# A change to a kernel

A Trainium2 kernel in raw Bass. Each change is traced through the code before it is run; then its result is given, and at the end why.

## The inputs

From the reference program:

~~~python
kernel_name = 'mk_conv_seq_d1_conv_nchw128_3d322e'
~~~

The reference program's inputs, by name, type and shape:

~~~text
x: float32 [32, 128, 56, 56]
L0_conv_w1: float32 [128, 128, 3, 3]
L0_conv_alpha1: float32 [1]
L0_conv_gamma1: float32 [128]
L0_conv_beta1: float32 [128]
L0_conv_w2: float32 [128, 128, 3, 3]
L0_conv_alpha2: float32 [1]
L0_conv_gamma2: float32 [128]
L0_conv_beta2: float32 [128]
~~~

## The kernel

This version passes the check below. Parts that the changes do not touch are left out, as marked.

~~~python
from contextlib import ExitStack
import concourse.bass as bass
import numpy as np
from concourse import mybir
F32 = mybir.dt.float32
F32R = mybir.dt.float32r
BF16 = mybir.dt.bfloat16
ALU = mybir.AluOpType
ACT = mybir.ActivationFunctionType
BN_EPS = 1e-5
Q_MIN, Q_MAX = -4.0, 3.0
ROUND = 12582912.0
SCALE = 24.0
SLOTS = 10
XBUFS = 7
ARENA_XBUFS = 6
KEPT = 4
HALVED = 2
def residual_block(nc, x, w1, alpha1, gamma1, beta1, w2, alpha2, gamma2, beta2, out):
    IMAGES, C, H, W = x.shape
    TAPS = w1.shape[2] * w1.shape[3]
    PIX = H * W
    GROUPS = 2
    G_TILES = 5
    TILES = GROUPS * G_TILES
    WINO = 4 * TILES
    N = TILES * W
    CHUNKS = [(40, 48), (48, 56)]
    NC = len(CHUNKS)
    PITCH = W + 1
    N_RUN = TILES * PITCH
    N_SIZE = (N_RUN + 7) // 8 * 8
    LEAD = 1
    M = 6
    PAIRS = M // 2
    QUAD = 4
    M_BANK = [2, 4, 6, 0, 4, 6]
    CHUNK_BANK = [2, 3]
    D_ROWS = H - WINO + 1
    D_PLANE = LEAD + D_ROWS * PITCH + 1
    P_PLANE = (LEAD + 2 * TILES * PITCH + 7) // 8 * 8
    D_SIZE = (D_PLANE + 7) // 8 * 8
    RELU_PARTS = [(WINO - 1, H), (0, WINO - 1)]
    NR = len(RELU_PARTS)
    SUMS = TAPS + 12
    WEIGHTS = TAPS + 15
    M_WEIGHT = [12, 15, 18, 21, 9, 6]
    NSQ = 3
    SUM_COLS = 4 + NC + 4
    COLS = SUM_COLS + NSQ
    SPILL = IMAGES - SLOTS
    STEPS = 2 * IMAGES
    AHEAD = 3
    PADS = 2 * (2 * PAIRS + 2) + 2
    LSQ_G = float(np.float32(1.0) / np.sqrt(np.float32(float(C * C * TAPS) * Q_MAX)))
    assert C == 128 and CHUNKS[0][0] == WINO and CHUNKS[-1][1] == H and SLOTS % 2 == 0 and SPILL % 2 == 0
    xi = x.rearrange("b c h w -> b c (h w)")
    oi = out.rearrange("b c h w -> b c (h w)")
    y1_dram = nc.dram_tensor("conv1_spill", (SPILL, C, PIX), F32, kind="Internal").ap()
    y2_dram = nc.dram_tensor("conv2_spill", (SPILL, C, PIX), F32, kind="Internal").ap()
    with ExitStack() as ctx:
        def sb(name, shape, dt):
            return ctx.enter_context(nc.sbuf_tensor(name, shape, dt))
        def sem(name):
            return ctx.enter_context(nc.semaphore(name))
        slots = sb("slots", [C, SLOTS, W + PIX], F32)
        AT_W, AT_D = 0, PIX
        AT_QP = AT_D + 2 * D_SIZE + 2 * N_SIZE
        AT_V = AT_QP + 6 * N
        AT_P = AT_V + M * N
        TEMPS = AT_P + 2 * PAIRS * P_PLANE
        XBUF_AT = [AT_W, AT_QP + 6 * N - PIX, AT_V, AT_D, AT_P, TEMPS - PIX]
# ... lines 73 to 77 left out
        def placed(name, n, dt, start):
            return nc.alloc_sbuf_tensor_at(name, [C, n], dt, offset=base + start * 4)
# ... lines 80 to 82 left out
        wT = [w1T, nc.alloc_sbuf_tensor_at("w2T", [C, WEIGHTS, C], F32R, offset=w2_base)]
# ... lines 84 to 89 left out
        m1, m3 = (placed(name, N_RUN, F32, AT_D + 2 * D_SIZE + k * N_SIZE) for k, name in enumerate(("m1", "m3")))
        d1, s1 = (placed(name, N_RUN, F32, TEMPS + k * N_SIZE) for k, name in enumerate(("d1", "s1")))
# ... lines 92 to 105 left out
        psum = ctx.enter_context(nc.psum_tensor("conv_psum", [C, 8, 512], F32))
# ... lines 107 to 136 left out
        m_done = sem("m_done")
        outer_done = sem("outer_done")
        outer_rows_ready = sem("outer_rows_ready")
        m_copied = sem("m_copied")
        sums_ready = sem("sums_ready")
        rows_ready = sem("rows_ready")
        chunk_done = sem("chunk_done")
        evac_done = sem("evac_done")
# ... lines 145 to 155 left out
        SR = 6
        RR = 4
        OR = 4
        OD = 2
        def slot(p, r0=0, r1=H):
            a, b = (r0 + 1) * W, (r1 + 1) * W
            if isinstance(p, int):
                return slots[:, p % SLOTS, a:b]
            return slots[:, bass.ds(p % SLOTS, 1), a:b].rearrange("c s n -> c (s n)")
        def every_fourth(p, r0):
            return slot(p, 0, WINO).rearrange("c (g r four w) -> c g r four w", g=GROUPS, four=4, w=W)[:, :, :, r0, :]
        def outer_two(p):
            rows = slot(p, 0, WINO).rearrange("c (r four w) -> c r four w", four=4, w=W)
            return rows[:, :, 0:4:3, :]
        def two_of_four(p, r0, first):
            rows = slot(p, r0, r0 + WINO).rearrange("c (r n) -> c r n", n=4 * W)
            return rows[:, :, first * W:(first + 2) * W]
        def dram_image(t, i):
            if isinstance(i, int):
                return t[i]
            return t[bass.ds(i, 1)].rearrange("b c n -> c (b n)")
        def rows_of(ap):
            return ap.rearrange("c (r w) -> c r w", w=W)
        def window(plane, r0, r1):
            at = LEAD + r0 * PITCH
            return plane[:, at:at + (r1 - r0) * PITCH].rearrange("c (r w) -> c r w", w=PITCH)[:, :, 0:W]
        def run_length(rows):
            return (rows * PITCH - 1 + 1) // 2 * 2
        def run(plane, r0, r1, shift):
            at = LEAD + r0 * PITCH + shift
            return plane[:, at:at + run_length(r1 - r0)]
        def bank_run(bank, rows):
            return psum[:, bank, 0:run_length(rows)]
        def bank_rows(bank, rows):
            at = bank * 512 - min(bank, 1)
            flat = psum.rearrange("c b n -> c (b n)")[:, at:at + rows * PITCH]
            col = min(bank, 1)
            return flat.rearrange("c (r w) -> c r w", w=PITCH)[:, :, col:col + W]
        def group_rows(bank):
            return psum[:, bank:bank + GROUPS, 0:G_TILES * PITCH].rearrange("c g (r w) -> c g r w", w=PITCH)[:, :, :, 0:W]
        G_RUN = run_length(G_TILES)
        def group_runs(bank):
            return psum[:, bank:bank + GROUPS, 0:G_RUN]
        def grouped(ap):
            return ap.rearrange("c (g n) -> c g n", g=GROUPS)[:, :, 0:G_RUN]
        def rows_in_group(ap, grp):
            return ap[:, grp * G_TILES * PITCH:(grp + 1) * G_TILES * PITCH].rearrange(
                "c (r w) -> c r w", w=PITCH)[:, :, 0:W]
        def pair_window(half, k):
            return window(v_plane[half][k], 0, 2 * TILES)
        def pair_rows(k):
            return rows_of(v_rows[:, 2 * k * N:2 * (k + 1) * N])
        W_LOTS = [[(0, 8), (8, 9), (9, 17), (17, SUMS)], [(0, 8), (8, 16), (16, SUMS)]]
        W_BANK = [[0, 1, 4, 5], [2, 3, 0]]
        EXPLICIT = 10
        TAKES = 6
        def w_bank(k, h):
            return psum[:, W_BANK[k][h], :].bitcast(BF16)
        def clip_taps(k):
            return nc.vector.tensor_scalar(w_raw[k], w_raw[k], tiny[:, 2 + k:3 + k], Q_MAX, ALU.mult, ALU.min)
        def round_taps(k):
            return nc.vector.tensor_scalar(w_raw[k], w_raw[k], Q_MIN, ROUND, ALU.max, ALU.add)
        def integer_taps(k):
            return nc.vector.tensor_scalar(w_int[k][:, 0:TAPS * C].rearrange("o (t c) -> o c t", t=TAPS),
                                           w_raw[k].rearrange("o (c t) -> o c t", t=TAPS),
                                           ROUND, None, ALU.subtract)
        SUM_OPS = 6
        def sum_taps(k, n):
            g0, g1, g2 = (w_int[k][:, kh * 3 * C:(kh + 1) * 3 * C] for kh in range(3))
            a, b, c, d = (w_int[k][:, (TAPS + 3 * j) * C:(TAPS + 3 * j + 3) * C] for j in range(4))
            out, in0, scalar, in1 = ((b, g2, 1.0, g0), (d, g2, 4.0, g0), (a, g1, 1.0, b), (b, g1, -1.0, b),
                                     (c, g1, 2.0, d), (d, g1, -2.0, d))[n]
            return nc.vector.scalar_tensor_tensor(out=out, in0=in0, scalar=scalar, in1=in1, op0=ALU.mult, op1=ALU.add)
        TURN = SLOTS - KEPT
        FINAL = ([(2 * SPILL + q, (2 * SPILL + q) % IMAGES, None) for q in range(TURN)]
                 + [(2 * SPILL + k % TURN, (SPILL + k) % IMAGES, k) for k in range(SPILL)]
                 + [(2 * SPILL + q, (2 * SPILL + q) % IMAGES, None) for q in range(TURN, SLOTS)])
        def parts_of(j):
            return [(0, H)] if j < IMAGES - HALVED else [(0, H // 2), (H // 2, H)]
        PARTS_BEFORE = [sum(len(parts_of(i)) for i in range(j)) for j in range(IMAGES + 1)]
        def stored(j):
            return out_stored[j % XBUFS], 16 * sum(len(parts_of(i)) for i in range(j % XBUFS, j + 1, XBUFS))
        block = ctx.enter_context(nc.Block())
        @block.sync
        def _(sp):
            def squared_through(g):
                sp.wait_ge(squared, g * NSQ + (NSQ + 1))
# ... lines 243 to 246 left out
            top = (WINO - 1) * W
            sp.dma_start(slot(0, WINO - 1, H), xi[0, :, top:PIX]).then_inc(x0_rest_landed, 16)
            sp.dma_start(slot(0, 0, WINO - 1), xi[0, :, 0:top]).then_inc(x0_top_landed, 16)
            sp.dma_start(slot(1), xi[1]).then_inc(x_landed[1], 16)
            sp.dma_start(w_raw[1], w2.rearrange("o c a b -> o (c a b)")).then_inc(w_landed[1], 16)
            sp.dma_start(slot(2), xi[2]).then_inc(x_landed[0], 16)
            def phase1_load(m, b, old=None, lot=None):
                sp.wait_ge(qp_ready, (m - 2) * 2 + 2)
                if isinstance(m, int) and m == SLOTS - 2:
                    sp.wait_ge(wT_ready, TAKES)
                if isinstance(m, int) and m == SLOTS - 1:
                    sp.wait_ge(w_int_ready[1], 1)
                if old is not None:
                    squared_through(old)
                    sp.wait_ge(y1_stored[b], lot * 16 + 16)
                sp.dma_start(slot(m), dram_image(xi, m)).then_inc(x_landed[b], 16)
            def phase1_store(k, b, lot):
                squared_through(k)
                if not (isinstance(lot, int) and lot == 0):
                    sp.wait_ge(y1_stored[b], lot * 16)
                sp.dma_start(dram_image(y1_dram, k), slot(k)).then_inc(y1_stored[b], 16)
            FIRST = SLOTS - AHEAD
            for k in range(FIRST):
# ... lines 270 to 281 left out
            def phase2_load(m, b, old, lot):
                sp.wait_ge(relu_ready, (m - 2) * NR + NR)
                squared_through(old + IMAGES)
                sp.wait_ge(y2_stored[b], lot * 16 + 16)
                sp.dma_start(slot(m + SPILL), dram_image(y1_dram, old)).then_inc(y1_landed[b], 16)
            def phase2_store(k, b, lot):
                squared_through(k + IMAGES)
                if not (isinstance(lot, int) and lot == 0):
                    sp.wait_ge(y2_stored[b], lot * 16)
                sp.dma_start(dram_image(y2_dram, k), slot(k + SPILL)).then_inc(y2_stored[b], 16)
            for k in range(FIRST):
                phase2_store(k, k % 2, k // 2)
# ... lines 294 to 301 left out
            def load_residual(j):
                sp.dma_start(xbuf[j % XBUFS], xi[FINAL[j][1]]).then_inc(res_landed[j % XBUFS], 16)
            def load_y2(j):
                sp.wait_ge(*stored(j - TURN))
                sp.dma_start(slot(FINAL[j][0]), y2_dram[FINAL[j][2]]).then_inc(y2_landed[j % XBUFS], 16)
            sp.wait_ge(m_done, IMAGES * QUAD + 1)
            load_residual(0)
            sp.wait_ge(v_ready, STEPS * PAIRS)
            load_residual(1)
            for k in range(PAIRS):
                sp.wait_ge(lo_ready[k], STEPS)
            load_residual(2)
            sp.wait_ge(chunk_done, STEPS * NC)
            sp.wait_ge(sums_ready, STEPS * SR - 2)
            load_residual(3)
            sp.wait_ge(m_done, STEPS * QUAD)
            load_residual(4)
            for b in range(2):
                sp.wait_ge(y2_stored[b], 16 * (SPILL // 2))
            sp.wait_ge(outer_done, STEPS * OD)
            load_residual(5)
            load_residual(6)
# ... lines 324 to 332 left out
        def _(pool):
# ... lines 334 to 345 left out
            def lo_of_pair(g, k):
                pool.wait_ge(hi_ready[k], g + 1)
                nc.gpsimd.tensor_tensor(pair_window(1, k), pair_rows(k), pair_window(0, k).bitcast(F32),
                                        ALU.subtract).then_inc(lo_ready[k], 1)
            pool.wait_ge(half_ready, 1)
            for k in range(2):
# ... lines 352 to 361 left out
        def _(act):
            for k, v in enumerate((gamma1, beta1, gamma2, beta2)):
                act.dma_start(gb[:, k:k + 1], v.rearrange("(c n) -> c n", n=1)).then_inc(small_landed, 16)
            def take(k, h, first, end, plane, scale):
                n = end - first
                nc.scalar.activation(wT[k][:, first:end, :],
                                     w_bank(k, h)[:, plane * C:(plane + n) * C].rearrange("c (t o) -> c t o", o=C),
                                     ACT.Copy, scale=scale).then_inc(wT_ready, 1)
            def take_w1():
                act.wait_ge(transposed, 1)
                take(0, 0, 0, 8, 0, SCALE)
                act.wait_ge(transposed, 2)
                take(0, 1, 8, 9, 0, SCALE)
                take(0, 0, 9, 12, 0, SCALE / 4)
                act.wait_ge(transposed, 3)
                take(0, 2, 12, 18, 0, -SCALE / 6)
                take(0, 2, 18, 20, 6, SCALE / 24)
                act.wait_ge(transposed, 4)
                take(0, 3, 20, 24, 0, SCALE / 24)
            def take_w2(h):
                act.wait_ge(transposed, len(W_LOTS[0]) + h + 1)
                if h == 0:
                    take(1, 0, 0, 8, 0, SCALE)
                    take(1, 0, 9, 12, 0, SCALE / 4)
                if h == 1:
                    take(1, 1, 8, 9, 0, SCALE)
                    take(1, 1, 12, 18, 1, -SCALE / 6)
                    take(1, 1, 18, 19, 7, SCALE / 24)
                if h == 2:
                    take(1, 2, 19, 24, 0, SCALE / 24)
            def hi_pair(g, k):
                act.wait_ge(v_ready, g * PAIRS + (k + 1))
                if not (isinstance(g, int) and g == 0):
                    if k < 2:
                        act.wait_ge(m_done, g * QUAD + (2 * k + 2 - QUAD))
                    else:
                        act.wait_ge(outer_done, g * OD)
                nc.scalar.copy(pair_window(0, k), pair_rows(k)).then_inc(hi_ready[k], 1)
            def hi_direct(g, p):
                if not (isinstance(g, int) and g == 0):
                    act.wait_ge(chunk_done, g * NC)
                nc.scalar.copy(window(d_plane[0], 0, D_ROWS),
                               rows_of(slot(p + SLOTS, WINO - 1))).then_inc(direct_hi_ready, 1)
            def take_m(g, j):
                if not (isinstance(g, int) and g == 0):
                    act.wait_ge(sums_ready, g * SR + (2 * j + 2 - SR))
                act.wait_ge(m_done, g * QUAD + (2 * j + 1))
                nc.scalar.copy(grouped((m1, m3)[j][:, :]), group_runs(M_BANK[2 * j])).then_inc(m_copied, 1)
            def take_chunk(g, p, b, j):
                r0, r1 = CHUNKS[j]
                col = 4 + j
                act.wait_ge(chunk_done, g * NC + (j + 1))
                nc.scalar.activation(rows_of(slot(p + SLOTS, r0, r1)), bank_rows(CHUNK_BANK[j], r1 - r0), ACT.Identity,
                                     accum_out=sums[b][:, col:col + 1]).then_inc(evac_done, 1)
            def square(g, p, b, phase, part, last=False):
                order = g * NSQ + (-1, 1, 2 if last else 3)[part]
                if part == 0 and isinstance(g, int) and g % IMAGES == 0:
                    order = g * NSQ
                if not (isinstance(order, int) and order == 0):
                    act.wait_ge(squared, order)
                if part == 0:
                    act.wait_ge(evac_done, g * NC + NC)
                    y, n = slot(p + 2 * SLOTS, WINO, H), (H - WINO) * W
                    into = squares[:, 0:n]
                elif part == 1:
                    act.wait_ge(rows_ready, g * RR + RR)
                    y, n = two_of_four(p + SLOTS, 0, 1), 2 * N
                    into = squares[:, 0:n].rearrange("c (r n) -> c r n", n=2 * W)
                else:
                    act.wait_ge(outer_rows_ready, g * OR + OR)
                    y, n = outer_two(p + SLOTS), 2 * N
                    into = squares[:, 0:n].rearrange("c (r two w) -> c r two w", two=2, w=W)
                col = SUM_COLS + part
                nc.scalar.activation(into, y, ACT.Square,
                                     bias=minus_shift[:, phase:phase + 1],
                                     accum_out=sums[b][:, col:col + 1]).then_inc(squared, 1)
            def relu(m, part):
                y = slot(m + SPILL, *RELU_PARTS[part])
                nc.scalar.activation(y, y, ACT.Relu, bias=affine[:, 0, 1:2],
                                     scale=affine[:, 0, 0:1]).then_inc(relu_ready, 1)
            def step(g, p, b, phase, first=False, last=False, input_ready=None, relu_next=None):
                take_m(g, 0)
                hi_pair(g, 2)
                if not last:
                    hi_pair(g + 1, 0)
                take_m(g, 1)
                if not first:
                    square(g - 1, p + (SLOTS - 1), 1 - b, phase, 2)
                if not last:
                    hi_pair(g + 1, 1)
                if relu_next is not None:
                    relu_next()
                if not last:
                    if not first:
                        act.wait_ge(totalled, g)
                    take_chunk(g + 1, p + 1, 1 - b, 0)
                square(g, p, b, phase, 1)
                if not last:
                    take_chunk(g + 1, p + 1, 1 - b, 1)
                    if input_ready is not None:
                        input_ready()
                        hi_direct(g + 2, p + 2)
                    square(g + 1, p + 1, 1 - b, phase, 0)
                if last:
                    square(g, p, b, phase, 2, last=True)
            def phase1(n, b, lot, **kind):
                def x_ready():
                    act.wait_ge(x_landed[b], lot * 16 + 16)
                step(n, n, b, 0, input_ready=x_ready, **kind)
# ... lines 471 to 474 left out
            hi_pair(0, 1)
            for j in range(NC):
                take_chunk(0, 0, 0, j)
            act.wait_ge(x_landed[1], 16)
            hi_direct(1, 1)
            act.wait_ge(shift_ready, 1)
            square(0, 0, 0, 0, 0)
            phase1(0, 0, 0, first=True)
            phase1(1, 1, 1)
            with act.Fori(1, (IMAGES - 2) // 2) as i:
# ... lines 485 to 488 left out
            for h in range(3):
                take_w2(h)
            def phase2(m, b, first=False, last=False, landed=None, more=True):
                def relu_next():
                    if landed is not None:
                        act.wait_ge(y1_landed[b], landed * 16)
                    for part in range(NR):
                        relu(m + 2, part)
                def relu_over():
                    act.wait_ge(relu_ready, m * NR + 3 * NR)
                step(m + IMAGES, m + SPILL, b, 1, first, last, relu_over if more else None,
                     relu_next if more else None)
# ... lines 501 to 526 left out
            for j, (p, image, _) in enumerate(FINAL):
                for n, (r0, r1) in enumerate(parts_of(j)):
# ... lines 529 to 533 left out
                    if j >= XBUFS and n == 0:
                        act.wait_ge(*stored(j - XBUFS))
                    act.dma_start(oi[image][:, r0 * W:r1 * W], z).then_inc(out_stored[j % XBUFS], 16)
        @block.vector
        def _(dve):
            steps = [0]
            def link(ins):
                steps[0] += 1
                ins.then_inc(dve_step, 1)
                dve.wait_ge(dve_step, steps[0])
# ... lines 544 to 552 left out
            link(nc.vector.tensor_tensor(alpha_squared[:, :], alpha[:, :], alpha[:, :], ALU.mult))
            def stt(out, in0, scalar, in1):
                return nc.vector.scalar_tensor_tensor(out=out, in0=in0, scalar=scalar, in1=in1,
                                                      op0=ALU.mult, op1=ALU.add)
            def at_least(semaphore, count):
                if not (isinstance(count, int) and count == 0):
                    dve.wait_ge(semaphore, count)
            def q_of(j, n=1):
                return q_rows[:, :].rearrange("c (i f) -> c i f", f=4 * W)[:, :, j * W:(j + n) * W]
            def p_of(j):
                return p_rows[:, :].rearrange("c (i f) -> c i f", f=2 * W)[:, :, j * W:(j + 1) * W]
            def make_front(g, p, between=None):
                v = [rows_of(v_rows[:, k * N:(k + 1) * N]) for k in range(M)]
                at_least(v_ready, g * PAIRS)
                stt(q_rows[:, :], slot(p, -1, WINO - 1), -4.0, slot(p, 1, WINO + 1)).then_inc(qp_ready, 1)
                dve.wait_ge(qp_ready, g * 2 + 1)
                at_least(lo_ready[0], g)
                nc.vector.tensor_tensor(v[0], q_of(2), q_of(1), ALU.add)
                nc.vector.tensor_tensor(v[1], q_of(2), q_of(1), ALU.subtract).then_inc(v_ready, 1)
                if between is not None:
                    between()
                nc.vector.tensor_tensor(p_rows[:, :].rearrange("c (i f) -> c i f", f=2 * W), two_of_four(p, 0, 2),
                                        two_of_four(p, 0, 0), ALU.subtract).then_inc(qp_ready, 1)
                dve.wait_ge(qp_ready, g * 2 + 2)
                at_least(lo_ready[1], g)
                stt(v[2], p_of(0), 2.0, p_of(1))
                stt(v[3], p_of(0), -2.0, p_of(1)).then_inc(v_ready, 1)
            def make_outer(g):
                at_least(lo_ready[2], g)
                both = v_rows[:, 4 * N:6 * N].rearrange("c (two r w) -> c r two w", two=2, w=W)
                q4 = q_rows[:, :].rearrange("c (i four w) -> c i four w", four=4, w=W)
                nc.vector.tensor_tensor(both, q4[:, :, 2:4, :], q4[:, :, 0:2, :], ALU.subtract).then_inc(v_ready, 1)
            def lo_direct(g, p):
                dve.wait_ge(direct_hi_ready, g + 1)
                nc.vector.tensor_tensor(window(d_plane[1], 0, D_ROWS), rows_of(slot(p, WINO - 1)),
                                        window(d_plane[0], 0, D_ROWS).bitcast(F32),
                                        ALU.subtract).then_inc(direct_lo_ready, 1)
            m2, m3_banks, m4 = (group_runs(M_BANK[k]) for k in (1, 2, 3))
            d, s = grouped(d1[:, :]), grouped(s1[:, :])
            def first_difference(g):
                at_least(outer_rows_ready, g * OR)
                dve.wait_ge(m_copied, g * 2 + 1)
                dve.wait_ge(m_done, g * QUAD + 2)
                nc.vector.tensor_tensor(d, grouped(m1[:, :]), m2, ALU.subtract).then_inc(sums_ready, 1)
                nc.vector.tensor_tensor(s, grouped(m1[:, :]), m2, ALU.add).then_inc(sums_ready, 1)
            def second_difference(g):
                dve.wait_ge(m_copied, g * 2 + 2)
                dve.wait_ge(m_done, g * QUAD + 4)
                nc.vector.tensor_tensor(m3_banks, grouped(m3[:, :]), m4, ALU.subtract).then_inc(sums_ready, 1)
                dve.wait_ge(sums_ready, g * SR + 3)
                nc.vector.tensor_tensor(m4, grouped(m3[:, :]), m4, ALU.add).then_inc(sums_ready, 1)
            def row(g, p, b, r, bank, scalar, in1, ready):
                for grp in range(GROUPS):
                    col = r + grp * (4 + NC)
                    in0 = psum[:, bank + grp, 0:G_TILES * PITCH].rearrange("c (r w) -> c r w", w=PITCH)[:, :, 0:W]
                    nc.vector.scalar_tensor_tensor(out=every_fourth(p, r)[:, grp, :, :], in0=in0, scalar=scalar,
                                                   in1=rows_in_group(in1, grp), op0=ALU.mult, op1=ALU.add,
                                                   accum_out=sums[b][:, col:col + 1]).then_inc(ready, 1)
            def inner_rows(g, p, b):
                row(g, p, b, 1, M_BANK[2], 2.0, d1, rows_ready)
                dve.wait_ge(sums_ready, g * SR + 4)
                row(g, p, b, 2, M_BANK[3], 4.0, s1, rows_ready)
                dve.wait_ge(rows_ready, g * RR + RR)
                stt(s, m4, 1.0, s).then_inc(sums_ready, 1)
                stt(d, m3_banks, 8.0, d).then_inc(sums_ready, 1)
            def outer_row(g, p, b, j):
                dve.wait_ge(outer_done, g * OD + (j + 1))
                dve.wait_ge(sums_ready, g * SR + (SR - 1 + j))
                row(g, p, b, (0, 3)[j], M_BANK[QUAD + j], 1.0, (s1, d1)[j], outer_rows_ready)
            def add_totals(g, b, phase, last=False):
                dve.wait_ge(squared, g * NSQ + (NSQ if last else NSQ + 1))
                at_least(totalled, g)
                nc.vector.tensor_tensor(totals[:, phase, :], totals[:, phase, :], sums[b][:, :],
                                        ALU.add).then_inc(totalled, 1)
            def find_shift(g, phase):
                dve.wait_ge(evac_done, g * NC + NC)
                link(nc.vector.reduce_sum(tiny[:, 13:14], sums[0][:, 4:4 + NC], mybir.AxisListType.X))
                nc.vector.tensor_scalar(minus_shift[:, phase:phase + 1], tiny[:, 13:14], -1.0 / ((H - WINO) * W), None,
                                        ALU.mult).then_inc(shift_ready, 1)
            def step(g, p, b, phase, first=False, last=False, input_ready=None):
                first_difference(g)
                second_difference(g)
                inner_rows(g, p, b)
                if not first and not last:
                    add_totals(g - 1, 1 - b, phase)
                if not last:
                    make_outer(g + 1)
                if input_ready is not None:
                    input_ready()
                    make_front(g + 2, p + 2, lambda: outer_row(g, p, b, 0))
                    lo_direct(g + 2, p + 2)
                else:
                    outer_row(g, p, b, 0)
                outer_row(g, p, b, 1)
                if last:
                    add_totals(g - 1, 1 - b, phase)
            def batchnorm_affine(phase):
# ... lines 650 to 655 left out
                link(nc.vector.reduce_sum(total, totals[:, phase, 0:SUM_COLS], mybir.AxisListType.X))
                link(nc.vector.tensor_scalar(off, total, 1.0 / n, minus_shift[:, phase:phase + 1], ALU.mult, ALU.add))
                link(nc.vector.tensor_scalar(t, off, off, None, ALU.mult))
                link(nc.vector.reduce_sum(squares_total, totals[:, phase, SUM_COLS:COLS], mybir.AxisListType.X))
                link(nc.vector.scalar_tensor_tensor(out=var, in0=squares_total, scalar=1.0 / n, in1=t,
                                                    op0=ALU.mult, op1=ALU.subtract))
                link(nc.vector.tensor_scalar(t, var, 0.0, alpha_squared[:, phase:phase + 1], ALU.max, ALU.mult))
                nc.vector.tensor_scalar(v, t, BN_EPS, None, ALU.add).then_inc(var_ready, 1)
                link(nc.vector.tensor_scalar(minus_mean, total, -1.0 / n, None, ALU.mult))
                dve.wait_ge(small_landed, 4 * 16)
# ... lines 666 to 671 left out
                nc.vector.tensor_scalar(affine[:, phase, 1:2], minus_mean, affine[:, phase, 0:1], be,
                                        ALU.mult, ALU.add).then_inc(affine_ready, 1)
            def phase1(n, b, lot, first=False):
                def x_ready():
                    dve.wait_ge(x_landed[b], lot * 16 + 16)
                step(n, n, b, 0, first, input_ready=x_ready)
# ... lines 678 to 714 left out
            batchnorm_affine(0)
            def phase2(m, b, first=False):
                def relu_over():
                    dve.wait_ge(relu_ready, m * NR + 3 * NR)
                step(m + IMAGES, m + SPILL, b, 1, first, input_ready=relu_over)
# ... lines 720 to 726 left out
            lo_direct(IMAGES + 1, SPILL + 1)
            phase2(0, 0, first=True)
            phase2(1, 1)
            with dve.Fori(1, (IMAGES - 2) // 2) as i:
                for b in range(2):
                    phase2(i * 2 + b, b)
            step(STEPS - 2, SPILL + IMAGES - 2, 0, 1)
            step(STEPS - 1, SPILL + IMAGES - 1, 1, 1, last=True)
            add_totals(STEPS - 1, 1, 1, last=True)
            batchnorm_affine(1)
            dve.wait_ge(affine_ready, 2)
            back = [0] * XBUFS
            for j, (p, _, spilled) in enumerate(FINAL):
                b = j % XBUFS
                dve.wait_ge(res_landed[b], 16 * (j // XBUFS + 1))
                if spilled is not None:
                    back[b] += 1
                    dve.wait_ge(y2_landed[b], 16 * back[b])
                for r0, r1 in parts_of(j):
                    z = slot(p, r0, r1)
                    nc.vector.scalar_tensor_tensor(out=z, in0=z, scalar=affine[:, 1, 0:1],
                                                   in1=xbuf[b][:, r0 * W:r1 * W],
                                                   op0=ALU.mult, op1=ALU.add).then_inc(added, 1)
        @block.tensor
        def _(pe):
            def transpose_lot(k, h):
                first, end = W_LOTS[k][h]
                for t in range(first, end):
                    last = nc.tensor.transpose(w_bank(k, h)[:, (t - first) * C:(t - first + 1) * C],
                                               w_int[k][:, t * C:(t + 1) * C], ident[:, :])
                last.then_inc(transposed, 1)
            def product(g, w, k):
                for grp in range(GROUPS):
                    for kw in range(3):
                        for half in range(2):
                            r0 = (k % 2) * TILES + grp * G_TILES
                            last = nc.tensor.matmul(bank_run(M_BANK[k] + grp, G_TILES),
                                                    w[:, M_WEIGHT[k] + kw, :],
                                                    run(v_plane[half][k // 2], r0, r0 + G_TILES, kw - 1),
                                                    start=(kw == 0 and half == 0),
                                                    stop=(kw == 2 and half == 1))
                return last
            def inner_products(g, w):
                first_step = isinstance(g, int) and g == 0
                for k in range(QUAD):
                    if k == 0:
                        pe.wait_ge(lo_ready[0], g + 1)
                        pe.wait_ge(evac_done, g * NC + NC)
                    if k == 2:
                        pe.wait_ge(lo_ready[1], g + 1)
                    if not first_step:
                        if k == 1:
                            pe.wait_ge(outer_rows_ready, g * OR - 2)
                        if k == 2:
                            pe.wait_ge(outer_rows_ready, g * OR)
                        if k == 3:
                            pe.wait_ge(sums_ready, g * SR)
                    product(g, w, k).then_inc(m_done, 1)
            def outer_products(g, w):
                pe.wait_ge(lo_ready[2], g + 1)
                for j in range(2):
                    pe.wait_ge(sums_ready, g * SR + (2, SR)[j])
                    product(g, w, QUAD + j).then_inc(outer_done, 1)
            taps = sorted(((kh, kw) for kh in range(3) for kw in range(3)), key=lambda t: t != (1, 1))
            def chunk(g, j, w):
                if j == 0:
                    pe.wait_ge(direct_lo_ready, g + 1)
                    if not (isinstance(g, int) and g % IMAGES == 0):
                        pe.wait_ge(m_copied, g * 2 - 1)
                for n, (kh, kw) in enumerate(taps):
                    r0 = CHUNKS[j][0] + kh - 1
                    r1 = min(H, CHUNKS[j][1] + kh - 1)
                    for half in range(2):
                        last = nc.tensor.matmul(bank_run(CHUNK_BANK[j], r1 - r0),
                                                w[:, kh * 3 + kw, :],
                                                run(d_plane[half], r0 - WINO + 1, r1 - WINO + 1, kw - 1),
                                                start=(n == 0 and half == 0), stop=(n == TAPS - 1 and half == 1))
                last.then_inc(chunk_done, 1)
            def chunks(g, w):
                for j in range(NC):
                    chunk(g, j, w)
            def convolve(g, w):
                inner_products(g, w)
                chunks(g + 1, w)
                outer_products(g, w)
            pe.wait_ge(ident_ready, 1)
            pe.wait_ge(w_int_ready[0], 1)
            transpose_lot(0, 0)
            transpose_lot(0, 1)
            pe.wait_ge(wT_ready, 2)
            pe.wait_ge(pads_ready, PADS)
            chunk(0, 0, wT[0])
            pe.wait_ge(w_int_ready[0], 2)
            transpose_lot(0, 2)
            transpose_lot(0, 3)
            chunk(0, 1, wT[0])
            pe.wait_ge(wT_ready, TAKES)
            convolve(0, wT[0])
            convolve(1, wT[0])
            with pe.Fori(1, IMAGES // 2 - 1) as i:
                for b in range(2):
                    convolve(i * 2 + b, wT[0])
            convolve(IMAGES - 2, wT[0])
            inner_products(IMAGES - 1, wT[0])
            outer_products(IMAGES - 1, wT[0])
            pe.wait_ge(w_int_ready[1], 2)
            pe.wait_ge(m_copied, IMAGES * 2 - 1)
            transpose_lot(1, 0)
            transpose_lot(1, 1)
            pe.wait_ge(sums_ready, IMAGES * SR)
            transpose_lot(1, 2)
            pe.wait_ge(wT_ready, 2 * TAKES)
            chunks(IMAGES, wT[1])
            with pe.Fori(IMAGES // 2, IMAGES - 1) as i:
                for b in range(2):
                    convolve(i * 2 + b, wT[1])
            convolve(STEPS - 2, wT[1])
            inner_products(STEPS - 1, wT[1])
            outer_products(STEPS - 1, wT[1])
_INS = ["x", "L0_conv_w1", "L0_conv_alpha1", "L0_conv_gamma1", "L0_conv_beta1",
        "L0_conv_w2", "L0_conv_alpha2", "L0_conv_gamma2", "L0_conv_beta2"]
def kernel(**inputs):
    import concourse.bacc as bacc
    from concourse.bass_utils import run_bass_kernel_spmd
    nc = bacc.Bacc("TRN2", target_bir_lowering=False, num_devices=1, dynamic_dma_scratch_size=1024)
    arrays, args = {}, []
    for name in _INS:
        a = np.ascontiguousarray(inputs[name])
        arrays[f"in_{name}"] = a
        args.append(nc.dram_tensor(f"in_{name}", a.shape, mybir.dt.from_np(a.dtype), kind="ExternalInput").ap())
    o = nc.dram_tensor("out", arrays["in_x"].shape, F32, kind="ExternalOutput").ap()
    residual_block(nc, *args, o)
    r = run_bass_kernel_spmd(nc, [arrays], core_ids=[0])
    return r.results[0]["out"]
~~~

## The check

Each version is built for the chip and then run in the instruction-level simulator with its race detector on. The run must end, and the outputs must be finite and agree with the reference within bounds. A version can fail by a data race, a semaphore race, a deadlock, NaN or inf, wrong values, a read of memory that it has not written, or a refusal by the build. The simulator fills memory that was never written with NaN and refuses most reads of bytes that still belong to an earlier tile.

## Change 1, to the kernel above

~~~diff
--- before.py
+++ after.py
@@ -34,8 +34,7 @@
     M = 6
     PAIRS = M // 2
     QUAD = 4
-    M_BANK = [2, 4, 6, 0, 4, 6]
-    CHUNK_BANK = [2, 3]
+    M_BANK = [[2, 4, 0, 6, 4, 2], [6, 4, 0, 2, 4, 6]]
     D_ROWS = H - WINO + 1
     D_PLANE = LEAD + D_ROWS * PITCH + 1
     P_PLANE = (LEAD + 2 * TILES * PITCH + 7) // 8 * 8
@@ -196,6 +195,8 @@
         G_RUN = run_length(G_TILES)
         def group_runs(bank):
             return psum[:, bank:bank + GROUPS, 0:G_RUN]
+        def chunk_bank(b, j):
+            return M_BANK[1 - b][0] + j
         def grouped(ap):
             return ap.rearrange("c (g n) -> c g n", g=GROUPS)[:, :, 0:G_RUN]
         def rows_in_group(ap, grp):
@@ -402,16 +403,16 @@
                     act.wait_ge(chunk_done, g * NC)
                 nc.scalar.copy(window(d_plane[0], 0, D_ROWS),
                                rows_of(slot(p + SLOTS, WINO - 1))).then_inc(direct_hi_ready, 1)
-            def take_m(g, j):
+            def take_m(g, b, j):
                 if not (isinstance(g, int) and g == 0):
                     act.wait_ge(sums_ready, g * SR + (2 * j + 2 - SR))
                 act.wait_ge(m_done, g * QUAD + (2 * j + 1))
-                nc.scalar.copy(grouped((m1, m3)[j][:, :]), group_runs(M_BANK[2 * j])).then_inc(m_copied, 1)
+                nc.scalar.copy(grouped((m1, m3)[j][:, :]), group_runs(M_BANK[b][2 * j])).then_inc(m_copied, 1)
             def take_chunk(g, p, b, j):
                 r0, r1 = CHUNKS[j]
                 col = 4 + j
                 act.wait_ge(chunk_done, g * NC + (j + 1))
-                nc.scalar.activation(rows_of(slot(p + SLOTS, r0, r1)), bank_rows(CHUNK_BANK[j], r1 - r0), ACT.Identity,
+                nc.scalar.activation(rows_of(slot(p + SLOTS, r0, r1)), bank_rows(chunk_bank(b, j), r1 - r0), ACT.Identity,
                                      accum_out=sums[b][:, col:col + 1]).then_inc(evac_done, 1)
             def square(g, p, b, phase, part, last=False):
                 order = g * NSQ + (-1, 1, 2 if last else 3)[part]
@@ -440,11 +441,11 @@
                 nc.scalar.activation(y, y, ACT.Relu, bias=affine[:, 0, 1:2],
                                      scale=affine[:, 0, 0:1]).then_inc(relu_ready, 1)
             def step(g, p, b, phase, first=False, last=False, input_ready=None, relu_next=None):
-                take_m(g, 0)
+                take_m(g, b, 0)
                 hi_pair(g, 2)
                 if not last:
                     hi_pair(g + 1, 0)
-                take_m(g, 1)
+                take_m(g, b, 1)
                 if not first:
                     square(g - 1, p + (SLOTS - 1), 1 - b, phase, 2)
                 if not last:
@@ -587,20 +588,20 @@
                 nc.vector.tensor_tensor(window(d_plane[1], 0, D_ROWS), rows_of(slot(p, WINO - 1)),
                                         window(d_plane[0], 0, D_ROWS).bitcast(F32),
                                         ALU.subtract).then_inc(direct_lo_ready, 1)
-            m2, m3_banks, m4 = (group_runs(M_BANK[k]) for k in (1, 2, 3))
+            m2, m3_banks, m4 = ([group_runs(M_BANK[b][k]) for b in range(2)] for k in (1, 2, 3))
             d, s = grouped(d1[:, :]), grouped(s1[:, :])
-            def first_difference(g):
+            def first_difference(g, b):
                 at_least(outer_rows_ready, g * OR)
                 dve.wait_ge(m_copied, g * 2 + 1)
                 dve.wait_ge(m_done, g * QUAD + 2)
-                nc.vector.tensor_tensor(d, grouped(m1[:, :]), m2, ALU.subtract).then_inc(sums_ready, 1)
-                nc.vector.tensor_tensor(s, grouped(m1[:, :]), m2, ALU.add).then_inc(sums_ready, 1)
-            def second_difference(g):
+                nc.vector.tensor_tensor(d, grouped(m1[:, :]), m2[b], ALU.subtract).then_inc(sums_ready, 1)
+                nc.vector.tensor_tensor(s, grouped(m1[:, :]), m2[b], ALU.add).then_inc(sums_ready, 1)
+            def second_difference(g, b):
                 dve.wait_ge(m_copied, g * 2 + 2)
                 dve.wait_ge(m_done, g * QUAD + 4)
-                nc.vector.tensor_tensor(m3_banks, grouped(m3[:, :]), m4, ALU.subtract).then_inc(sums_ready, 1)
+                nc.vector.tensor_tensor(m3_banks[b], grouped(m3[:, :]), m4[b], ALU.subtract).then_inc(sums_ready, 1)
                 dve.wait_ge(sums_ready, g * SR + 3)
-                nc.vector.tensor_tensor(m4, grouped(m3[:, :]), m4, ALU.add).then_inc(sums_ready, 1)
+                nc.vector.tensor_tensor(m4[b], grouped(m3[:, :]), m4[b], ALU.add).then_inc(sums_ready, 1)
             def row(g, p, b, r, bank, scalar, in1, ready):
                 for grp in range(GROUPS):
                     col = r + grp * (4 + NC)
@@ -609,16 +610,16 @@
                                                    in1=rows_in_group(in1, grp), op0=ALU.mult, op1=ALU.add,
                                                    accum_out=sums[b][:, col:col + 1]).then_inc(ready, 1)
             def inner_rows(g, p, b):
-                row(g, p, b, 1, M_BANK[2], 2.0, d1, rows_ready)
+                row(g, p, b, 1, M_BANK[b][2], 2.0, d1, rows_ready)
                 dve.wait_ge(sums_ready, g * SR + 4)
-                row(g, p, b, 2, M_BANK[3], 4.0, s1, rows_ready)
+                row(g, p, b, 2, M_BANK[b][3], 4.0, s1, rows_ready)
                 dve.wait_ge(rows_ready, g * RR + RR)
-                stt(s, m4, 1.0, s).then_inc(sums_ready, 1)
-                stt(d, m3_banks, 8.0, d).then_inc(sums_ready, 1)
+                stt(s, m4[b], 1.0, s).then_inc(sums_ready, 1)
+                stt(d, m3_banks[b], 8.0, d).then_inc(sums_ready, 1)
             def outer_row(g, p, b, j):
                 dve.wait_ge(outer_done, g * OD + (j + 1))
                 dve.wait_ge(sums_ready, g * SR + (SR - 1 + j))
-                row(g, p, b, (0, 3)[j], M_BANK[QUAD + j], 1.0, (s1, d1)[j], outer_rows_ready)
+                row(g, p, b, (0, 3)[j], M_BANK[b][QUAD + j], 1.0, (s1, d1)[j], outer_rows_ready)
             def add_totals(g, b, phase, last=False):
                 dve.wait_ge(squared, g * NSQ + (NSQ if last else NSQ + 1))
                 at_least(totalled, g)
@@ -630,8 +631,8 @@
                 nc.vector.tensor_scalar(minus_shift[:, phase:phase + 1], tiny[:, 13:14], -1.0 / ((H - WINO) * W), None,
                                         ALU.mult).then_inc(shift_ready, 1)
             def step(g, p, b, phase, first=False, last=False, input_ready=None):
-                first_difference(g)
-                second_difference(g)
+                first_difference(g, b)
+                second_difference(g, b)
                 inner_rows(g, p, b)
                 if not first and not last:
                     add_totals(g - 1, 1 - b, phase)
@@ -755,40 +756,45 @@
                     last = nc.tensor.transpose(w_bank(k, h)[:, (t - first) * C:(t - first + 1) * C],
                                                w_int[k][:, t * C:(t + 1) * C], ident[:, :])
                 last.then_inc(transposed, 1)
-            def product(g, w, k):
+            def product(g, b, w, k):
                 for grp in range(GROUPS):
                     for kw in range(3):
                         for half in range(2):
                             r0 = (k % 2) * TILES + grp * G_TILES
-                            last = nc.tensor.matmul(bank_run(M_BANK[k] + grp, G_TILES),
+                            last = nc.tensor.matmul(bank_run(M_BANK[b][k] + grp, G_TILES),
                                                     w[:, M_WEIGHT[k] + kw, :],
                                                     run(v_plane[half][k // 2], r0, r0 + G_TILES, kw - 1),
                                                     start=(kw == 0 and half == 0),
                                                     stop=(kw == 2 and half == 1))
                 return last
-            def inner_products(g, w):
+            def inner_products(g, b, w):
                 first_step = isinstance(g, int) and g == 0
                 for k in range(QUAD):
                     if k == 0:
                         pe.wait_ge(lo_ready[0], g + 1)
-                        pe.wait_ge(evac_done, g * NC + NC)
                     if k == 2:
                         pe.wait_ge(lo_ready[1], g + 1)
+                    if k == 3:
+                        pe.wait_ge(evac_done, g * NC + NC)
                     if not first_step:
+                        if k == 0:
+                            pe.wait_ge(sums_ready, g * SR)
                         if k == 1:
                             pe.wait_ge(outer_rows_ready, g * OR - 2)
-                        if k == 2:
+                        if k == 3:
                             pe.wait_ge(outer_rows_ready, g * OR)
-                        if k == 3:
-                            pe.wait_ge(sums_ready, g * SR)
-                    product(g, w, k).then_inc(m_done, 1)
-            def outer_products(g, w):
+                    product(g, b, w, k).then_inc(m_done, 1)
+            def outer_products(g, b, w, last=False):
                 pe.wait_ge(lo_ready[2], g + 1)
-                for j in range(2):
-                    pe.wait_ge(sums_ready, g * SR + (2, SR)[j])
-                    product(g, w, QUAD + j).then_inc(outer_done, 1)
+                pe.wait_ge(sums_ready, g * SR + 2)
+                product(g, b, w, QUAD).then_inc(outer_done, 1)
+                if last:
+                    pe.wait_ge(m_copied, g * 2 + 1)
+                else:
+                    pe.wait_ge(evac_done, g * NC + 2 * NC)
+                product(g, b, w, QUAD + 1).then_inc(outer_done, 1)
             taps = sorted(((kh, kw) for kh in range(3) for kw in range(3)), key=lambda t: t != (1, 1))
-            def chunk(g, j, w):
+            def chunk(g, b, j, w):
                 if j == 0:
                     pe.wait_ge(direct_lo_ready, g + 1)
                     if not (isinstance(g, int) and g % IMAGES == 0):
@@ -797,52 +803,50 @@
                     r0 = CHUNKS[j][0] + kh - 1
                     r1 = min(H, CHUNKS[j][1] + kh - 1)
                     for half in range(2):
-                        last = nc.tensor.matmul(bank_run(CHUNK_BANK[j], r1 - r0),
+                        last = nc.tensor.matmul(bank_run(chunk_bank(b, j), r1 - r0),
                                                 w[:, kh * 3 + kw, :],
                                                 run(d_plane[half], r0 - WINO + 1, r1 - WINO + 1, kw - 1),
                                                 start=(n == 0 and half == 0), stop=(n == TAPS - 1 and half == 1))
                 last.then_inc(chunk_done, 1)
-            def chunks(g, w):
+            def chunks(g, b, w):
                 for j in range(NC):
-                    chunk(g, j, w)
-            def convolve(g, w):
-                inner_products(g, w)
-                chunks(g + 1, w)
-                outer_products(g, w)
+                    chunk(g, b, j, w)
+            def convolve(g, b, w):
+                inner_products(g, b, w)
+                chunks(g + 1, 1 - b, w)
+                outer_products(g, b, w)
             pe.wait_ge(ident_ready, 1)
             pe.wait_ge(w_int_ready[0], 1)
             transpose_lot(0, 0)
             transpose_lot(0, 1)
             pe.wait_ge(wT_ready, 2)
             pe.wait_ge(pads_ready, PADS)
-            chunk(0, 0, wT[0])
+            chunk(0, 0, 0, wT[0])
             pe.wait_ge(w_int_ready[0], 2)
             transpose_lot(0, 2)
             transpose_lot(0, 3)
-            chunk(0, 1, wT[0])
+            chunk(0, 0, 1, wT[0])
             pe.wait_ge(wT_ready, TAKES)
-            convolve(0, wT[0])
-            convolve(1, wT[0])
+            convolve(0, 0, wT[0])
+            convolve(1, 1, wT[0])
             with pe.Fori(1, IMAGES // 2 - 1) as i:
                 for b in range(2):
-                    convolve(i * 2 + b, wT[0])
-            convolve(IMAGES - 2, wT[0])
-            inner_products(IMAGES - 1, wT[0])
-            outer_products(IMAGES - 1, wT[0])
+                    convolve(i * 2 + b, b, wT[0])
+            convolve(IMAGES - 2, 0, wT[0])
+            inner_products(IMAGES - 1, 1, wT[0])
+            outer_products(IMAGES - 1, 1, wT[0], last=True)
             pe.wait_ge(w_int_ready[1], 2)
-            pe.wait_ge(m_copied, IMAGES * 2 - 1)
-            transpose_lot(1, 0)
-            transpose_lot(1, 1)
             pe.wait_ge(sums_ready, IMAGES * SR)
-            transpose_lot(1, 2)
+            for h in range(3):
+                transpose_lot(1, h)
             pe.wait_ge(wT_ready, 2 * TAKES)
-            chunks(IMAGES, wT[1])
+            chunks(IMAGES, 0, wT[1])
             with pe.Fori(IMAGES // 2, IMAGES - 1) as i:
                 for b in range(2):
-                    convolve(i * 2 + b, wT[1])
-            convolve(STEPS - 2, wT[1])
-            inner_products(STEPS - 1, wT[1])
-            outer_products(STEPS - 1, wT[1])
+                    convolve(i * 2 + b, b, wT[1])
+            convolve(STEPS - 2, 0, wT[1])
+            inner_products(STEPS - 1, 1, wT[1])
+            outer_products(STEPS - 1, 1, wT[1], last=True)
 _INS = ["x", "L0_conv_w1", "L0_conv_alpha1", "L0_conv_gamma1", "L0_conv_beta1",
         "L0_conv_w2", "L0_conv_alpha2", "L0_conv_gamma2", "L0_conv_beta2"]
 def kernel(**inputs):
~~~

### Trace

1. The hunks, in order.
 - `M_BANK` becomes one list per parity: b=0 `[2,4,0,6,4,2]`, b=1 `[6,4,0,2,4,6]`. `CHUNK_BANK` goes.
 - New `chunk_bank(b, j) = M_BANK[1 - b][0] + j`: b=0 gives 6, 7 and b=1 gives 2, 3.
 - ScalarE: `take_m` takes b, and `take_chunk` reads `chunk_bank(b, j)`.
 - VectorE: `m2`, `m3_banks`, `m4` and the row banks are indexed by b.
 - TensorE `inner_products`: the `evac_done` wait moves from k=0 to k=3, the `sums_ready` wait from k=3 to k=0, and the full `outer_rows_ready` wait from k=2 to k=3.
 - TensorE `outer_products`: the second product waits on `evac_done` (or `m_copied` when last) instead of `sums_ready` at SR.
 - Phase boundary: all three w2 transpose lots come after `sums_ready >= IMAGES*SR`; the separate `m_copied` wait goes. Every call passes b.

2. Shapes. The chunk rows imply H=56; with W=56, PITCH is 57. A group writes `run_length(5)` = 284 columns and a chunk 456, each inside 512. `bank_rows(7, 8)` starts flat at 3583 and spans 456, ending at 4039, below 4096. Its first element, in bank 6, is sliced away by `col=1`. For bank 6 the data start at 3072, where the matmul wrote column 0. `M_BANK + grp` reaches at most 7. Operands are legal: VectorE still takes one PSUM input per instruction (`grouped(m3)` is SBUF, and so is `s`).

3. Bank occupants.
 - Even g: k0 2-3, k1 4-5, k2 0-1, k3 6-7, chunk(g+1) with b=1 2-3, k4 4-5, k5 2-3.
 - Odd g: k0 6-7, k1 4-5, k2 0-1, k3 2-3, chunk(g+1) with b=0 6-7, k4 4-5, k5 6-7.

4. Does k0 overwrite something live? For g=2 banks 2-3 last held m4 of step 1. Its last readers are `row(..., 2, M_BANK[b][3], ...)` and `stt(s, m4[b], ...)`. VectorE waits `rows_ready` at g*RR+RR before the stt, whose increment is the fifth of that step. k0 waits `sums_ready >= 2*6=12`, the sixth of step 1. Both readers are covered. For g=3 banks 6-7 held m4 of step 2, and the wait is 18, closing it likewise.

5. k1 in 4-5: the last occupant is k4 of g-1, read by `outer_row(g-1, 0)`, which gives two increments. `outer_rows_ready >= g*OR - 2` counts exactly those. k2 in 0-1: the last occupant is `m3_banks` of g-1, last read by the sixth sums increment, already awaited at k0. Dropping the full outer-row wait at k2 exposes nothing, since k5 never sits in 0-1.

6. k3 for g=2 goes to 6-7. During step 1, chunk(2) and then k5(1) were there. `evac_done >= 2*2+2=6` covers images 0 to 2, and `outer_rows_ready >= 8` covers both rows of k5(1). For g=3 in banks 2-3, chunk(3) and k5(2) are covered by 8 and 12. At g=0 only chunk(0) used 6-7, and `evac_done >= 2` guards it. Without a previous step the other waits are rightly skipped.

7. Chunk(g+1) lands where k0(g) was. The sole reader of k0(g) is `take_m(g, b, 0)`. `chunk` waits `m_copied >= (g+1)*2-1 = 2g+1`, exactly that copy. Two chunks use two banks of the pair and both copies of k0 come from one instruction, so one wait suffices.

8. k4 in 4-5 overwrites m2; `sums_ready >= g*SR+2` follows both reads. k5 shares its pair with chunk(g+1): `evac_done >= g*NC+2*NC` is both chunks of g+1 read. In a final step no chunk follows, and k0(g) is the occupant: `m_copied >= 2g+1`. Was the old `sums_ready` at SR needed for m4? In even g m4 is in 6-7 while k5 is in 2-3; in odd g the reverse. No shared bank.

9. Do writer and reader parities agree? TensorE runs `chunks(g + 1, 1 - b, w)`; ScalarE runs `take_chunk(g + 1, p + 1, 1 - b, ...)`. The prologue has `chunk(0, 0, j)` and `take_chunk(0, 0, 0, j)`: banks 6, 7 on both sides. VectorE's step uses b with even and odd g, including `step(STEPS-2, ..., 0)` and `step(STEPS-1, ..., 1)`. ScalarE's boundary call for image IMAGES is left out; its b cannot be read, though `find_shift` uses `sums[0]`.

10. Prologue transposes of w1 use banks 0, 1, 4, 5; chunk(0) uses 6, 7. `wT_ready >= 6` before convolve(0) covers k1 and k2, since `take_w1` makes six increments. No `first_mm` clear reaches another open group: each product group has its own bank, and by the Trainium skill's PSUM page such a clear stays in the 2 KiB bank written.

11. Phase boundary. w2 transposes write 2, 3 and 0. After step IMAGES-1 (odd), 2-3 held m4 and 0-1 `m3_banks`; `sums_ready >= IMAGES*SR` ends both. The dropped `m_copied` count IMAGES*2-1 is implied, as first differences need that copy. k0(IMAGES) then writes 2-3 after `wT_ready >= 12`, with takes 2+3+1.

12. chunks(IMAGES, 0) go to 6-7, where k5(IMAGES-1) sits until `outer_row` j=1 reads it, and the `m_copied` wait is skipped here. Is that read ordered? `chunk` waits `direct_lo_ready >= IMAGES+1`. That lo needs the second phase's relu'd input; relu uses `affine`, made by `batchnorm_affine(0)` from totals. `add_totals(IMAGES-1)` needs squares of the outer rows, which waited `outer_rows_ready`. The affine body is partly left out, but the printed `affine_ready` increment and relu's operand carry the chain. The read precedes the chunks.

13. Does the new `evac_done` wait before k5(g) form a cycle? ScalarE reaches `take_chunk(g+1, 1)` after `hi_pair(g, 2)` (needs `outer_done` g*2), `hi_pair(g+1, 1)` (needs k3(g)), `totalled >= g`, and `square(g, part 1)` (needs `rows_ready`). VectorE supplies `rows_ready` from inner rows after m_done of k3. `add_totals(g-1)` needs squared 3g+1, reached by `square(g-1, part 2)` earlier in ScalarE's step. None needs k5(g). VectorE's `outer_row(g, 1)` comes last, after `lo_direct(g+2)`, whose hi copy follows chunk evacuation. No cycle.

14. k3(g) waits on outer rows of g-1, hence k5(g-1), hence evacuation of chunk g in ScalarE's step g-1. That points backward only. k0(g) waits on sums of g-1, issued before VectorE's `make_front(g+1)`. Also backward.

15. Who leaned on the removed implication `outer_done` after `sums_ready`? `hi_pair(g, 2)` overwrites the outer plane, read only by TensorE. m1 and m3 reuse has its own `sums_ready` waits. `load_residual(3)` waits `sums_ready >= STEPS*SR-2` directly. `load_residual(5)` covers planes up to TEMPS, not d1 or s1. The seventh buffer's placement is left out; under the old waits `outer_row` still read s1 and d1 after `outer_done`, so that wait never released them.

16. Semaphores: `sums_ready` is incremented by VectorE only, `evac_done` and `m_copied` by ScalarE only, so moved waits have ordered incrementers. Fori bounds give b constant and expressions linear in i.

17. Forecast: every bank reuse found has a counted wait, and progress looks cycle-free. The riskiest new access is chunks(IMAGES) writing 6-7 after k5 of the last phase-1 step, closed by `pe.wait_ge(direct_lo_ready, g + 1)`. The remaining doubt is the left-out boundary calls. A pass is expected.

Verdict before the run: it passes the check (chance of passing: 90 in 100).

### Result

The version passed the check.

## Why change 1 passed

A near version failed with a data race:

~~~text
PsumBankConflict: PSUM bank conflict (core 0): PE WRITE(conv_psum) and the earlier Activation READ(conv_psum) both use PSUM bank 6, partitions 0-31, and nothing orders them: the earlier instruction is Activation instruction #14 and engine PE is only synchronized with Activation instructions through #13.
Prior Instruction I-692 : ACT Activation wait:S[chunk_done]>=1 out=[dt.float32@slots_set+2296:[[31920, 128], [1, 448]], dt.float32@sums0_set+4:[[13, 128], [1, 1]]] in=[dt.float32@conv_psum_set+3072:[[4096, 128], [57, 8], [1, 56]], 0, 1, 0] func=ActivationFunctionType.Identity  update:S[evac_done]++1
[cut]
~~~

From that version to this one:

~~~diff
--- before.py
+++ after.py
@@ -775,4 +775,6 @@
                     if k == 2:
                         pe.wait_ge(lo_ready[1], g + 1)
+                    if k == 3:
+                        pe.wait_ge(evac_done, g * NC + NC)
                     if not first_step:
                         if k == 0:
~~~

The riskiest place is the fourth inner product, k=3, in an even step. `M_BANK[0][3]` is 6, and `chunk_bank(0, j)` gives 6 and 7. At g=0, TensorE therefore writes the banks from which ScalarE's `take_chunk` may still be reading chunk(0). The wait `if k == 3: pe.wait_ge(evac_done, g * NC + NC)` requires evac_done >= 2, so both reads are finished.

The near version lacks only this wait. Its message names a PE write to bank 6 against Activation #14, whose input starts at conv_psum+3072. That is 6*512, the first chunk's evacuation with `wait:S[chunk_done]>=1`. The PE write is likely k=3 of step 0. The waits on `sums_ready` and `outer_rows_ready` are skipped at g=0.

In later steps of a phase, the second outer product of g-1 already waits for the same count, (g-1)*NC + 2*NC. The new wait therefore decides g=0. It also decides g=IMAGES, where the preceding outer product is called with `last=True` and waits on `m_copied` instead (no run shows this case failing: not run).

The rule comes from the message: two engines may not use one PSUM bank and quadrant unordered. The Trainium skill's PSUM page states the same hazard for the chip. The other reuses are ordered by counted waits. The pass itself shows only the simulator's view.

The trace in hindsight. The forecast was right. Step 6 decided it: "At g=0 only chunk(0) used 6-7, and `evac_done >= 2` guards it" is the very pair in the message. It did not single out g=IMAGES, where the same wait is needed again.

Step 15 is false in "read only by TensorE": `lo_of_pair` on GpSimd also reads `pair_window(0, k)`. That read is still ordered, because `outer_products` waits for `lo_ready[2]` before it raises `outer_done`.

The recounted values 284, 456, 4039, 12, 3g+1 and six takes per weight set hold. Step 12 rested partly on the left-out body of `batchnorm_affine`, and step 9 left the boundary call's parity open. The pass settles both in the simulator.

To carry over. When PSUM banks alternate by step parity and a wait moves to a later product, check the first step of each phase, where the waits of the preceding step are skipped or replaced, for a reader still in the bank.
